# A change to a kernel

A Trainium2 kernel in Tile for eight cores. Each change is traced through the code before it is run; then its result is given, and at the end why.

## The inputs

From the reference program:

~~~python
kernel_name = 'mk_adj_preln_d1_adj_r2_ccd68d'
_drawn_inputs = setup_float32
def setup_float32(seed: int=0):
    np.random.seed(seed)
    _w = jnp.asarray
    def _rec_inputs():
        import jax
        import jax.numpy as jnp
        _gk = jax.random.key(0)
        x = -9.806e-05 + 1 * jax.random.normal(jax.random.fold_in(_gk, 1), (4096, 64), jnp.float32)
        _a = jax.random.bernoulli(jax.random.fold_in(_gk, 2), 0.00390625, (4096, 4096))
        _a = jnp.logical_or(_a, jnp.swapaxes(_a, -1, -2))
        _a = jnp.logical_or(_a, jnp.eye(4096, dtype=bool))
        _af = _a.astype(jnp.float32)
        adj = _af
        return (x, adj)
    x, adj = _rec_inputs()
    def _L0_gnn_setup():
        import jax, jax.numpy as jnp
        import numpy as np
        N, D_IN, D_OUT = (4096, 64, 64)
        MAX_NEIGH = 100
        DECAY = 0.5
        key = jax.random.key(0)
        k1, k2, k3, k4 = jax.random.split(key, 4)
        stdv = 1.0 / np.sqrt(D_OUT)
        inputs = {'input': jax.random.normal(k1, (N, D_IN), dtype=jnp.float32), 'adj': jax.random.randint(k2, (N, N), 0, 2).astype(jnp.float32), 'weight': jax.random.uniform(k3, (D_IN, D_OUT), minval=-stdv, maxval=stdv, dtype=jnp.float32), 'bias': jax.random.uniform(k4, (D_OUT,), minval=-stdv, maxval=stdv, dtype=jnp.float32)}
        return inputs
    _L0_gnn_all = _L0_gnn_setup()
    _L0_gnn_in = {k: v for k, v in _L0_gnn_all.items() if k in ('weight', 'bias')}
    del _L0_gnn_all
    return {'x': x, 'adj': adj, 'L0_gnn_weight': _L0_gnn_in['weight'], 'L0_gnn_bias': _L0_gnn_in['bias']}
def setup_float32(seed=0):
    import zlib
    import numpy as np
    out = dict(_drawn_inputs(seed))
    spreads = {}
    factors = {}
    for name, (base, spread) in spreads.items():
        noise = np.random.default_rng([zlib.crc32(name.encode()), seed]).standard_normal(out[name].shape)
        drawn = base * np.exp(spread * noise) if base else spread * noise
        out[name] = jnp.asarray(drawn.astype(out[name].dtype))
    for name, factor in factors.items():
        out[name] = (out[name] * factor).astype(out[name].dtype)
    return out
def setup_inputs():
    return {k: jnp.asarray(v).astype(jnp.bfloat16) for k, v in setup_float32(0).items()}
~~~

## The kernel

This version passes the check below.

~~~python
import concourse.bass as bass
from concourse import mybir
BF = mybir.dt.bfloat16
F32 = mybir.dt.float32
I16 = mybir.dt.int16
ALU = mybir.AluOpType
ACTF = mybir.ActivationFunctionType
ENG = mybir.EngineType
def input_shard_spec():
    return {"adj": (("core_a", "core_b", "hbm"), None)}
def kernel(tc, ins, outs):
    nc = tc.nc
    x, adj, wt, bias = ins["x"], ins["adj"], ins["L0_gnn_weight"], ins["L0_gnn_bias"]
    out = outs[0]
    R = 512
    NB = 32
    groups = [(29, 3), (26, 3), (22, 4), (18, 4), (14, 4), (10, 4), (6, 4), (2, 4), (0, 2)]
    XAT = {0: 1, 3: 0}
    LATE = 4
    TA = 3
    gof = {lo + k: gi for gi, (lo, n) in enumerate(groups) for k in range(n)}
    with tc.sbuf_pool(name="sb", bufs=1) as sb, tc.psum_pool(name="ps", bufs=1) as ps:
        xt = [sb.tile([128, 1024], BF, name=f"xt{h}") for h in range(2)]
        raw = {}
        def load(gi):
            lo, n = groups[gi]
            raw[gi] = sb.tile([128, n, R], BF, name=f"raw{gi}")
            nc.sync.dma_start_transpose(out=raw[gi][:], in_=adj[:, lo * 128:(lo + n) * 128])
        with tc.manual_schedule(engines={ENG.SP}):
            for gi in range(len(groups)):
                if gi in XAT:
                    h = XAT[gi]
                    nc.sync.dma_start_transpose(
                        out=xt[h][:].rearrange("p (c r) -> p c r", c=1),
                        in_=x[h * 2048:(h + 1) * 2048, :].flatten().rearrange("(r c) -> r c", c=128))
                load(gi)
        tri = sb.tile([128, 2, 64], BF, name="tri")
        nc.gpsimd.memset(tri[:], -128.0)
        for par in range(2):
            nc.gpsimd.affine_select(out=tri[:, par, :], in_=tri[:, par, :], pattern=[[-2, 64]],
                                    compare_op=ALU.is_ge, fill=0.0, base=-par, channel_multiplier=1)
            nc.gpsimd.affine_select(out=tri[:, par, :], in_=tri[:, par, :], pattern=[[-2, 64]],
                                    compare_op=ALU.not_equal, fill=12800.0, base=-par, channel_multiplier=1)
        neg = sb.tile([128, 128], BF, name="neg")
        nc.vector.memset(neg[:], -128.0)
        warm = sb.tile([128, 512], BF, name="warm")
        nc.vector.memset(warm[:], 1.0)
        eps = sb.tile([128, 1], F32, name="eps")
        nc.vector.memset(eps[:], 1e-5)
        pre = sb.tile([128, 1], F32, name="pre")
        nc.scalar.activation(pre[:], eps[:], ACTF.Sqrt)
        cen = sb.tile([128, 128], BF, name="cen")
        nc.vector.memset(cen[:], 0.0)
        for q in range(2):
            nc.vector.memset(cen[q * 64:(q + 1) * 64, q * 64:(q + 1) * 64], -1.0 / 64)
        nc.gpsimd.affine_select(out=cen[:], in_=cen[:], pattern=[[-1, 128]],
                                compare_op=ALU.not_equal, fill=63.0 / 64, base=0, channel_multiplier=1)
        wv = sb.tile([128, 65], BF, name="wv")
        nc.vector.memset(wv[0:64, 64:65], 0.0)
        nc.vector.memset(wv[64:128, 0:64], 0.0)
        nc.vector.memset(wv[64:128, 64:65], 1.0 / 64)
        nc.scalar.dma_start(out=wv[0:64, 0:64], in_=wt[:, :])
        bb = sb.tile([128, 64], BF, name="bb")
        pid = nc.gpsimd.partition_id()
        xr = sb.tile([128, 4, 64], BF, name="xr")
        xb = sb.tile([128, 4, 64], F32, name="xb")
        sup = [sb.tile([128, n, 64], BF, name=f"sup{n0}") for n0, n in [(25, 7), (18, 7), (11, 7), (4, 7), (0, 4)]]
        accA = ps.tile([128, TA, 64], F32, name="accA")
        bankB = ps.tile([128, 512], F32, name="bankB")
        accB = bankB[:, 0:(4 - TA) * 64].rearrange("p (t d) -> p t d", d=64)
        hs = [sb.tile([128, 8, 2, 64], BF, name=f"hs{q}") for q in range(4)]
        cps = {}
        def center(q):
            cps[q] = ps.tile([128, 512], F32, name="c", tag="wk", bufs=6)
            nc.tensor.matmul(cps[q][:], lhsT=cen[:], rhs=xt[q // 2][:, q % 2 * 512:q % 2 * 512 + 512], start=True, stop=True)
        cs = {}
        def copy_c(q, eng=None):
            cs[q] = sb.tile([128, 512], BF, name=f"cs{q}")
            if eng is None:
                nc.scalar.copy(cs[q][:], cps[q][:])
            else:
                eng.tensor_copy(out=cs[q][:], in_=cps[q][:])
        def half(q, par):
            return cs[q][par * 64:par * 64 + 64, :].rearrange("p (b l) -> p b l", l=64)
        def rectify(q, pars=(0, 1)):
            for par in pars:
                nc.vector.tensor_scalar(out=hs[q][0:64, :, par, :], in0=half(q, par), scalar1=0.0, scalar2=None,
                                        op0=ALU.max)
        def square(q, par, eng):
            o = hs[q][64:128, :, par, :]
            if eng is nc.scalar:
                nc.scalar.activation(o, half(q, par), ACTF.Square)
            else:
                eng.tensor_tensor(out=o, in0=half(q, par), in1=half(q, par), op=ALU.mult)
        sups = [(25, 7), (18, 7), (11, 7), (4, 7), (0, 4)]
        sps, rss = {}, {}
        def sup_mm(i):
            b0, n = sups[i]
            s = sps[i] = ps.tile([128, n, 65], F32, name="s", tag="wk", bufs=6)
            for k in range(n):
                q, r = divmod(b0 + k, 8)
                nc.tensor.matmul(s[:, k, :], lhsT=hs[q][:, r, :, :], rhs=wv[:], start=(k == 0), stop=(k == n - 1),
                                 skip_group_check=True)
        def sup_std(i):
            rss[i] = sb.tile([128, sups[i][1]], F32, name=f"sd{i}")
            nc.scalar.activation(rss[i][:], sps[i][:, :, 64], ACTF.Sqrt, bias=eps[:])
        def sup_inv(i):
            sd = rss[i]
            rss[i] = sb.tile([128, sups[i][1]], F32, name=f"rs{i}")
            nc.vector.reciprocal(rss[i][:], sd[:])
        ss = {}
        def sup_copy(i):
            n = sups[i][1]
            ss[i] = sb.tile([128, n, 64], F32, name=f"ss{i}")
            nc.scalar.copy(ss[i][:], sps[i][:, :, 0:64])
        def sup_mul(i):
            n = sups[i][1]
            nc.gpsimd.tensor_tensor(out=sup[i][:], in0=ss[i][:],
                                    in1=rss[i][:].unsqueeze(2).to_broadcast([128, n, 64]), op=ALU.mult)
        def sup_of(b):
            for i, (b0, n) in enumerate(sups):
                if b >= b0:
                    return sup[i][:, b - b0, :]
        w, wB = {}, {}
        def out_t(b, t, last=False):
            acc, k, first = (accA, t, 0) if t < TA else (accB, t - TA, TA)
            gi = gof[b]
            if gi < LATE:
                lhsT = w[b][:, t * 128:t * 128 + 128]
            elif t < TA:
                lhsT = w[b][:, t * 128:t * 128 + 128]
            else:
                lhsT = wB[b][:, (t - TA) * 128:(t - TA) * 128 + 128]
            nc.tensor.matmul(acc[:, k, :], lhsT=lhsT.bitcast(BF), rhs=sup_of(b), start=(b == NB - 1 and t == first),
                             stop=last, skip_group_check=True)
        tril = tri[:].rearrange("p a l -> p (a l)")
        parts = ((0, 2), (2, TA), (TA, 4))
        every = [sb.tile([32 * (t1 - t0), 8, 256], BF, name=f"every{k}") for k, (t0, t1) in enumerate(parts)]
        with tc.manual_schedule(engines={ENG.PE, ENG.DVE, ENG.Activation, ENG.Pool}):
            def dummies(k):
                for _ in range(k):
                    nc.tensor.matmul(bankB[:], lhsT=warm[:, 0:128], rhs=warm[:], start=True, stop=True)
            mq, cq, pt = {}, {}, {}
            ready, emitted = [NB], [NB - 1]
            def m(b):
                return mq[gof[b]][:, b - groups[gof[b]][0], :]
            def carry(b):
                return m(31) if b == 30 else cq[gof[b]][:, b - groups[gof[b]][0], :]
            def mask(b, n):
                gi = gof[b]
                lo, total = groups[gi]
                if gi not in mq:
                    mq[gi] = sb.tile([128, total, R], BF, name=f"mq{gi}")
                k = b - n + 1 - lo
                nc.vector.tensor_scalar(out=mq[gi][:, k:k + n, :], in0=raw[gi][:, k:k + n, :], scalar1=0.0,
                                        scalar2=None, op0=ALU.not_equal)
            def slot(b):
                gi = gof[b]
                if gi not in cq:
                    cq[gi] = sb.tile([128, groups[gi][1], R], BF, name=f"cq{gi}")
                return carry(b)
            def add(b):
                if 0 <= b < 30:
                    nc.vector.tensor_tensor(out=slot(b), in0=carry(b + 1), in1=m(b + 1), op=ALU.add)
            def mm(b):
                full = gof[b] < LATE
                cols = (lambda v: v) if full else (lambda v: v[:, 0:128 * TA])
                p = ps.tile([128, R if full else 128 * TA], F32, name="p", tag="wk", bufs=6)
                pt[b] = p[:]
                o = p[:]
                nc.tensor.matmul(o, lhsT=tril, rhs=cols(m(b)), start=True, stop=(b == NB - 1))
                if b < NB - 1:
                    nc.tensor.matmul(o, lhsT=neg[:], rhs=cols(carry(b)), start=False, stop=True)
            def relu(b):
                t = sb.tile([128, pt[b].shape[-1]], I16, name=f"w{b}")
                w[b] = t[:]
                nc.scalar.activation(w[b], pt[b], ACTF.Relu)
            lp = {}
            def late(gi, k0=0, q=None, eng=None):
                late_mm(gi, k0, q)
                late_relu(gi, k0, q, eng)
            def late_mm(gi, k0=0, q=None):
                n, q = 4 - TA, q or groups[gi][1]
                p = ps.tile([128, q, 128 * n], F32, name="pB", tag="wk", bufs=6)
                o = lp[gi, k0] = p[:]
                cols = lambda v: v[:, k0:k0 + q, 128 * TA:R]
                nc.tensor.matmul(o, lhsT=tril, rhs=cols(mq[gi]), start=True, stop=False)
                nc.tensor.matmul(o, lhsT=neg[:], rhs=cols(cq[gi]), start=False, stop=True)
            def late_relu(gi, k0=0, q=None, eng=None):
                n, q = 4 - TA, q or groups[gi][1]
                p = lp[gi, k0]
                wt_ = sb.tile([128, q, 128 * n], I16, name=f"wB{gi}_{k0}")
                for k in range(q):
                    wB[groups[gi][0] + k0 + k] = wt_[:, k, :]
                if eng is None:
                    nc.scalar.activation(wt_[:], p, ACTF.Relu)
                else:
                    eng.tensor_scalar(out=wt_[:], in0=p, scalar1=0.0, scalar2=None, op0=ALU.max)
            def late_outs(gi, k0=0, q=None, last=False):
                for k in range(k0, k0 + (q or groups[gi][1])):
                    for t in range(TA, 4):
                        out_t(groups[gi][0] + k, t, last and k == k0)
            def sup_out(i):
                sup_mul(i)
                ready[0] = sups[i][0]
            def outs(b, most=NB):
                for _ in range(most):
                    e = emitted[0]
                    if e >= max(b, ready[0]):
                        for t in range(4 if gof[e] < LATE else TA):
                            out_t(e, t, e == 0)
                        emitted[0] -= 1
            def block(b, most=2):
                mm(b)
                relu(b)
                outs(b + 3, most)
            dummies(5)
            for q in (3, 2):
                center(q)
            dummies(2)
            copy_c(3)
            copy_c(2)
            square(3, 1, nc.gpsimd)
            square(2, 0, nc.gpsimd)
            square(3, 0, nc.scalar)
            rectify(3)
            mask(31, 1)
            mm(31)
            relu(31)
            mask(30, 1)
            mm(30)
            mask(29, 1)
            add(29)
            nc.scalar.dma_start(out=bb[:], in_=bias[:].unsqueeze(0).to_broadcast([128, 64]))
            sup_mm(0)
            sup_std(0)
            sup_copy(0)
            relu(30)
            mm(29)
            relu(29)
            rectify(2, (0,))
            add(28)
            mask(28, 1)
            mm(28)
            square(2, 1, nc.scalar)
            relu(28)
            sup_inv(0)
            sup_out(0)
            mask(27, 1)
            add(27)
            mm(27)
            relu(27)
            mask(26, 1)
            add(26)
            rectify(2, (1,))
            mm(26)
            add(25)
            outs(29)
            sup_mm(1)
            sup_std(1)
            sup_copy(1)
            relu(26)
            mask(25, 1)
            mm(25)
            relu(25)
            mask(24, 1)
            add(24)
            outs(28)
            mm(24)
            relu(24)
            mask(23, 1)
            add(23)
            sup_inv(1)
            sup_out(1)
            outs(27)
            mm(23)
            center(1)
            copy_c(1)
            relu(23)
            mask(22, 1)
            add(22)
            outs(25)
            mm(22)
            relu(22)
            center(0)
            copy_c(0)
            square(1, 0, nc.scalar)
            square(1, 1, nc.gpsimd)
            square(0, 0, nc.gpsimd)
            square(0, 1, nc.gpsimd)
            add(21)
            outs(24)
            mask(21, 1)
            mm(21)
            relu(21)
            mask(20, 1)
            add(20)
            rectify(1)
            mm(20)
            relu(20)
            outs(23)
            mask(19, 1)
            add(19)
            mm(19)
            relu(19)
            outs(22)
            sup_mm(2)
            sup_std(2)
            sup_copy(2)
            mask(18, 1)
            add(18)
            mm(18)
            relu(18)
            outs(21)
            mask(17, 1)
            add(17)
            mm(17)
            relu(17)
            outs(20)
            mask(16, 1)
            add(16)
            rectify(0)
            sup_inv(2)
            sup_out(2)
            mm(16)
            relu(16)
            sup_mm(3)
            sup_mm(4)
            sup_std(3)
            sup_copy(3)
            sup_std(4)
            sup_copy(4)
            mask(15, 1)
            add(15)
            block(15, 2)
            mask(14, 1)
            add(14)
            block(14, 3)
            add(13)
            mask(13, 1)
            late_mm(LATE, 2, 2)
            block(13, 2)
            for b in range(12, -1, -1):
                mask(b, 1)
                add(b)
                if b in (12, 11):
                    sup_inv(15 - b)
                    sup_out(15 - b)
                if b == 11:
                    nc.gpsimd.dma_start(out=xr[:], in_=x[bass.ds(pid * R, R), :].rearrange("(t p) d -> p t d", t=4))
                if b == 11:
                    late_relu(LATE, 2, 2)
                if b == 8:
                    late_relu(LATE, 0, 2)
                mm(b)
                relu(b)
                if b == 12:
                    late_mm(LATE, 0, 2)
                outs(b + 3, 2)
            nc.vector.tensor_tensor(out=xb[:], in0=xr[:], in1=bb[:].unsqueeze(1).to_broadcast([128, 4, 64]), op=ALU.add)
            with tc.collective(replica_groups=[list(range(8))], shared_outs=[e[:] for e in every], sems=len(parts)) as cc:
                def finish(acc, t0, t1):
                    res = sb.tile([128, (t1 - t0) * 64], BF, name=f"res{t0}")
                    nc.vector.scalar_tensor_tensor(out=res[:].rearrange("p (t d) -> p t d", d=64), in0=acc,
                                                   scalar=float(2 ** 27), in1=xb[:, t0:t1, :], op0=ALU.mult, op1=ALU.add)
                    for t in range(t0, t1):
                        (k, o), = [(k, 32 * (t - u0)) for k, (u0, u1) in enumerate(parts) if u0 <= t < u1]
                        cc.remote_dma_broadcast_einops(every[k][o:o + 32, :, :], res[:, (t - t0) * 64:(t - t0 + 1) * 64],
                                                       remote_sem=cc.sems[k], repeat="R (a f) d -> S a R (f d)",
                                                       sizes={"f": 4})
                g = len(groups) - 1
                late(LATE + 1, 2, 2, nc.vector)
                outs(1)
                late(LATE + 1, 0, 2)
                outs(0)
                finish(accA[:], 0, TA)
                late(LATE + 2, 2, 2)
                late(LATE + 2, 0, 2)
                late(g - 1, 2, 2, nc.vector)
                late(g - 1, 0, 2)
                late(g, 1, 1, nc.vector)
                late(g, 0, 1)
                late_outs(LATE)
                late_outs(LATE + 1)
                late_outs(LATE + 2)
                late_outs(g - 1, 2, 2)
                late_outs(g - 1, 0, 2)
                late_outs(g, 1, 1)
                late_outs(g, 0, 1, True)
                finish(accB, TA, 4)
                for k, (t0, t1) in enumerate(parts):
                    cc.wait_inc(cc.sems[k], 16 * (t1 - t0), acquire=[every[k][:]])
            for k, (t0, t1) in enumerate(parts):
                nc.sync.dma_start(out=out[:, :].rearrange("(r q f) d -> q r (f d)", r=8, q=128)[32 * t0:32 * t1],
                                  in_=every[k][:])
~~~

## The check

Each version is built for the chip and then run in the instruction-level simulator with its race detector on. The run must end, and the outputs must be finite and agree with the reference within bounds. A version can fail by a data race, a semaphore race, a deadlock, NaN or inf, wrong values, a read of memory that it has not written, or a refusal by the build. The simulator fills memory that was never written with NaN and refuses most reads of bytes that still belong to an earlier tile. Tile gives a tile its slot at its first write; tiles of one tag take their slots in the order in which the code first writes them, while other ready work may be reordered; a deadlock over slots is found when the kernel is built.

## Change 1, to the kernel above

~~~diff
--- before.py
+++ after.py
@@ -48,7 +48,7 @@
         eps = sb.tile([128, 1], F32, name="eps")
         nc.vector.memset(eps[:], 1e-5)
         pre = sb.tile([128, 1], F32, name="pre")
-        nc.scalar.activation(pre[:], eps[:], ACTF.Sqrt)
+        nc.scalar.activation(pre[:], eps[:], ACTF.Relu)
         cen = sb.tile([128, 128], BF, name="cen")
         nc.vector.memset(cen[:], 0.0)
         for q in range(2):
@@ -93,7 +93,7 @@
             else:
                 eng.tensor_tensor(out=o, in0=half(q, par), in1=half(q, par), op=ALU.mult)
         sups = [(25, 7), (18, 7), (11, 7), (4, 7), (0, 4)]
-        sps, rss = {}, {}
+        sps = {}
         def sup_mm(i):
             b0, n = sups[i]
             s = sps[i] = ps.tile([128, n, 65], F32, name="s", tag="wk", bufs=6)
@@ -101,22 +101,17 @@
                 q, r = divmod(b0 + k, 8)
                 nc.tensor.matmul(s[:, k, :], lhsT=hs[q][:, r, :, :], rhs=wv[:], start=(k == 0), stop=(k == n - 1),
                                  skip_group_check=True)
-        def sup_std(i):
-            rss[i] = sb.tile([128, sups[i][1]], F32, name=f"sd{i}")
-            nc.scalar.activation(rss[i][:], sps[i][:, :, 64], ACTF.Sqrt, bias=eps[:])
-        def sup_inv(i):
-            sd = rss[i]
-            rss[i] = sb.tile([128, sups[i][1]], F32, name=f"rs{i}")
-            nc.vector.reciprocal(rss[i][:], sd[:])
         ss = {}
         def sup_copy(i):
             n = sups[i][1]
-            ss[i] = sb.tile([128, n, 64], F32, name=f"ss{i}")
-            nc.scalar.copy(ss[i][:], sps[i][:, :, 0:64])
+            ss[i] = sb.tile([128, n, 65], F32, name=f"ss{i}")
+            nc.scalar.copy(ss[i][:], sps[i][:])
         def sup_mul(i):
             n = sups[i][1]
-            nc.gpsimd.tensor_tensor(out=sup[i][:], in0=ss[i][:],
-                                    in1=rss[i][:].unsqueeze(2).to_broadcast([128, n, 64]), op=ALU.mult)
+            rs = sb.tile([128, n], F32, name=f"rs{i}")
+            nc.gpsimd.tensor_scalar(out=rs[:], in0=ss[i][:, :, 64], scalar1=1e-5, scalar2=-0.5, op0=ALU.add, op1=ALU.pow)
+            nc.gpsimd.tensor_tensor(out=sup[i][:], in0=ss[i][:, :, 0:64],
+                                    in1=rs[:].unsqueeze(2).to_broadcast([128, n, 64]), op=ALU.mult)
         def sup_of(b):
             for i, (b0, n) in enumerate(sups):
                 if b >= b0:
@@ -233,7 +228,6 @@
             add(29)
             nc.scalar.dma_start(out=bb[:], in_=bias[:].unsqueeze(0).to_broadcast([128, 64]))
             sup_mm(0)
-            sup_std(0)
             sup_copy(0)
             relu(30)
             mm(29)
@@ -244,7 +238,6 @@
             mm(28)
             square(2, 1, nc.scalar)
             relu(28)
-            sup_inv(0)
             sup_out(0)
             mask(27, 1)
             add(27)
@@ -257,7 +250,6 @@
             add(25)
             outs(29)
             sup_mm(1)
-            sup_std(1)
             sup_copy(1)
             relu(26)
             mask(25, 1)
@@ -270,7 +262,6 @@
             relu(24)
             mask(23, 1)
             add(23)
-            sup_inv(1)
             sup_out(1)
             outs(27)
             mm(23)
@@ -305,7 +296,6 @@
             relu(19)
             outs(22)
             sup_mm(2)
-            sup_std(2)
             sup_copy(2)
             mask(18, 1)
             add(18)
@@ -320,15 +310,12 @@
             mask(16, 1)
             add(16)
             rectify(0)
-            sup_inv(2)
             sup_out(2)
             mm(16)
             relu(16)
             sup_mm(3)
             sup_mm(4)
-            sup_std(3)
             sup_copy(3)
-            sup_std(4)
             sup_copy(4)
             mask(15, 1)
             add(15)
@@ -344,7 +331,6 @@
                 mask(b, 1)
                 add(b)
                 if b in (12, 11):
-                    sup_inv(15 - b)
                     sup_out(15 - b)
                 if b == 11:
                     nc.gpsimd.dma_start(out=xr[:], in_=x[bass.ds(pid * R, R), :].rearrange("(t p) d -> p t d", t=4))
~~~

### Trace

1. The hunks, in order.
 - `pre` activation: function `Sqrt` becomes `Relu`; buffers `pre`, `eps`, ScalarE.
 - `sps, rss = {}, {}` becomes `sps = {}`; the dictionary `rss` is gone.
 - `sup_std` (ACT, reads column 64 of PSUM tile `s`, writes `sd{i}`) and `sup_inv` (DVE, writes `rs{i}`) are deleted.
 - `sup_copy`: `ss{i}` grows from [128, n, 64] to [128, n, 65] F32; the copy takes the whole of `sps[i]`.
 - `sup_mul`: a Pool `tensor_scalar` (add 1e-5, pow -0.5) writes a new `rs{i}` [128, n]; the Pool multiply reads `ss[i][:, :, 0:64]` and `rs`.
 - The remaining hunks delete five `sup_std` calls and the `sup_inv` calls for 0, 1, 2 and, through `15 - b`, 3 and 4.

2. `pre`. `nc.vector.memset(eps[:], 1e-5)` writes `eps` before `nc.scalar.activation(pre[:], eps[:], ACTF.Relu)` reads it. `pre` has no reader, before or after. Does any remaining activation still need the `Sqrt` table? The remaining functions are `Relu`, `Square` and the plain copy; the only other `Sqrt` stood in `sup_std`. The Trainium skill's page "ScalarE: Activation LUTs" also says that a compiler pass places a table load before each activation that needs one, so an early warm-up is about time only. `eps` also lost its use as a bias; nothing else names it.

3. Names. Is `rss`, `sup_std` or `sup_inv` still named somewhere? The old readers of `rss` were `sup_std`, `sup_inv` and `sup_mul`; the first two are deleted and the third now uses its local `rs`. The calls stood in the body for i = 0, 1, 2, 3, 4 (`sup_std`) and 0, 1, 2 plus `sup_inv(15 - b)` in the loop; the diff strikes each one. `sup_out` still calls `sup_mul(i)` and sets `ready[0] = sups[i][0]`, so no NameError is met.

4. The copy. For i = 0, n = 7: `s` is [128, 7, 65] F32, 455 words or 1820 bytes, inside one 2 KiB bank. `sup_mm` runs k = 0..6, each matmul writing `s[:, k, :]`, all 65 columns, because `rhs=wv[:]` is [128, 65]. Trip k = 0 carries `start=True`; k = 3 covers words 195..259; k = 6 covers 390..454. Are all words that the wider copy reads written? Yes: 7 × 65 = 455. For i = 4, n = 4: 260 words, all written. Output `ss[i]` has shape [128, n, 65], equal to the input. Source PSUM, destination SBUF, ScalarE: legal.

5. Does column 64 hold the variance? `wv[0:64, 64:65]` is 0.0 and `wv[64:128, 64:65]` is 1/64. Rows 64..127 of `hs[q]` hold squares of the centred values, from `square`. So column 64 is the mean of the squares, nonnegative, as it was for the removed `Sqrt` with bias `eps`. Columns 0..63 come from `wt` in rows 0..63 and zeros below, unchanged.

6. The new Pool instruction. `in0=ss[i][:, :, 64]` is SBUF, [128, n] with a step of 65 words; `rs[:]` is [128, n] F32 in SBUF. The Trainium skill says GPSIMD cannot access PSUM; both operands are SBUF, and this is exactly why the column is carried in `ss`. Two immediates, ops `add` then `pow`: (v + 1e-5)^-0.5. The base is at least 1e-5, so the power is at most about 316 and finite, with no NaN from a negative base. The old value was 1/sqrt(v + 1e-5), the same function. A later dimension steps along the partition, never across, since 65 × 7 stays in the tile row.

7. Is `pow` accepted on Pool? The Trainium skill does not say which ALU operations a Pool `tensor_scalar` takes; it describes the engine as the flexible DSP one. The printed code uses `mult`, `is_ge` and `not_equal` on it. An unsupported operation would be a refusal. Nothing printed makes it one, so this stays as a residual risk and not a finding.

8. Ordering between the two Pool instructions. The skill's GPSIMD page warns that consecutive Pool instructions are no barrier between cores, where one core reads partitions another wrote. Here each partition of `rs` is read on the same partition, hence by the core that wrote it. Beyond that, `rs` is a tile, so Tile tracks the read after write and places any wait needed. The broadcast `rs[:].unsqueeze(2).to_broadcast([128, n, 64])` is the old form over a tile of the same shape. `in0=ss[i][:, :, 0:64]` gives [128, n, 64]; `sup[i]` is [128, n, 64]. Shapes agree for n = 7 and n = 4.

9. Who writes `ss{i}` before Pool reads it? `sup_copy(0)` precedes `sup_out(0)`; `sup_copy(1)`, `sup_out(1)`; `sup_copy(2)`, `sup_out(2)`; `sup_copy(3)` and `sup_copy(4)` stand before `block(15, 2)`, and `sup_out(3)`, `sup_out(4)` at b = 12 and b = 11. The cross-engine wait from ACT to Pool already existed for the multiply; now the first Pool instruction carries it.

10. Slots of tag `wk`, 6 buffers. First writes are the PE matmuls in `center`, `mm`, `sup_mm`, `late_mm`; none is moved. A slot of `s` was freed after `sup_std` and `sup_copy`; now after `sup_copy` alone, which sits at the same place on ACT with one predecessor less. Could a cycle appear? Every changed wait runs from later code to earlier code: ACT copy on PE, Pool power on ACT copy, PE `out_t` on Pool. DVE no longer waits on ACT for `sd`. Removing edges and adding one backward-pointing instruction on Pool leaves the order acyclic. Apart from the `tensor_scalar` that each earlier `sup_mul` now adds, Pool's queue before each `sup_out` is unchanged: for example the three Pool squares after `copy_c(0)` precede `sup_out(2)`.

11. PSUM banks. Only PE and ACT touch the bank of `s`, and the copy waits for the matmuls. One former reader is gone, no new one appears.

12. SBUF. `ss` grows by 28 bytes four times and 16 once, 128 bytes; the removed `sd` tiles held 28 × 4 + 16 = 128 bytes. `rs` has its old size and one call per i, so the names are unique. Padding aside, growth is nil.

13. Precision and semaphores. `rs` stays F32, and the result is rounded to BF when `sup` is written, as earlier. The collective's counts, `16 * (t1 - t0)` per part, touch nothing here. `outs` depends on `ready[0]`, whose updates at 25, 18, 11, 4, 0 come at the same places, so the 32 blocks are emitted in the same order.

14. Weighing. No fault was established. The riskiest new access is Pool's read of column 64 of `ss[i]`, written by `nc.scalar.copy(ss[i][:], sps[i][:])` over all 65 columns. What remains open is whether `pow` is taken on Pool; if it fails, it would be by refusal. The forecast is that the version passes.

Verdict before the run: it passes the check (chance of passing: 88 in 100).

### Result

The version was refused by the build.

~~~text
AssertionError: tensor_scalar on nc.gpsimd: op0=add and op1=pow must each be one of bypass, add, subtract, mult, max, min, is_equal, is_gt, is_ge, is_le, is_lt, the Pool engine's TENSOR_SCALAR op set (neuron-cc: NCC_IXCG966 "Instruction engine check failed (Pool)"; a bit-vector op pair is a Vector-engine-only form there, NCC_IBIR766). not_equal and the bit-vector ops run on nc.vector.tensor_scalar; divide, pow, mod and abs_max on neither engine's tensor_scalar
~~~

## Why change 1 failed

Another version passed the same check. Against the failing version:

~~~diff
--- before.py
+++ after.py
@@ -45,10 +45,10 @@
         nc.vector.memset(neg[:], -128.0)
         warm = sb.tile([128, 512], BF, name="warm")
         nc.vector.memset(warm[:], 1.0)
-        eps = sb.tile([128, 1], F32, name="eps")
-        nc.vector.memset(eps[:], 1e-5)
+        nh = sb.tile([128, 1], F32, name="nh")
+        nc.vector.memset(nh[:], -0.5)
         pre = sb.tile([128, 1], F32, name="pre")
-        nc.scalar.activation(pre[:], eps[:], ACTF.Relu)
+        nc.scalar.activation(pre[:], nh[:], ACTF.Relu)
         cen = sb.tile([128, 128], BF, name="cen")
         nc.vector.memset(cen[:], 0.0)
         for q in range(2):
@@ -109,7 +109,8 @@
         def sup_mul(i):
             n = sups[i][1]
             rs = sb.tile([128, n], F32, name=f"rs{i}")
-            nc.gpsimd.tensor_scalar(out=rs[:], in0=ss[i][:, :, 64], scalar1=1e-5, scalar2=-0.5, op0=ALU.add, op1=ALU.pow)
+            nc.gpsimd.tensor_scalar(out=rs[:], in0=ss[i][:, :, 64], scalar1=1e-5, scalar2=None, op0=ALU.add)
+            nc.gpsimd.tensor_tensor(out=rs[:], in0=rs[:], in1=nh[:].to_broadcast([128, n]), op=ALU.pow)
             nc.gpsimd.tensor_tensor(out=sup[i][:], in0=ss[i][:, :, 0:64],
                                     in1=rs[:].unsqueeze(2).to_broadcast([128, n, 64]), op=ALU.mult)
         def sup_of(b):
~~~

The refused line is in `sup_mul`: `nc.gpsimd.tensor_scalar(out=rs[:], in0=ss[i][:, :, 64], scalar1=1e-5, scalar2=-0.5, op0=ALU.add, op1=ALU.pow)`. The rule comes from the message: on `nc.gpsimd`, both `op0` and `op1` of `tensor_scalar` must be in a listed set. That set holds `add` but not `pow`. The message adds that `pow` belongs to neither engine's `tensor_scalar`, so moving the same instruction to `nc.vector` would not make it legal.

The line is rejected by an assertion on its op pair, while the instruction is being built. Its shapes, values and ordering play no part. The first call is likely `sup_out(0)`, which calls `sup_mul(0)`; the message does not name the index.

The repair splits the pair. One Pool `tensor_scalar` keeps only `op0=ALU.add` with `scalar2=None`. A Pool `tensor_tensor` then applies `ALU.pow` with `in1=nh[:].to_broadcast([128, n])`. The exponent therefore has to be a tile, and `nc.vector.memset(nh[:], -0.5)` fills it; `eps`, by then read only by `pre`, gives way to `nh`. This is a cure: the illegal pair is gone and (v + 1e-5)^-0.5 is still what is computed.

On a chip. The build refuses this version, so no program exists and nothing reaches a chip.

The trace in hindsight. Step 7 went wrong. It asked the deciding question, "Is `pow` accepted on Pool?", and then closed it with "Nothing printed makes it one, so this stays as a residual risk and not a finding." Its evidence did not fit: `mult` stood in a Pool `tensor_tensor`, while `is_ge` and `not_equal` were `compare_op` values of `affine_select`. The kernel before the change issued no Pool `tensor_scalar` at all; its `tensor_scalar` calls ran on `nc.vector`, with `max` and `not_equal`. The message even excludes `not_equal` from Pool's `tensor_scalar`.

Step 6 checked the instruction's memory, strides and finite result, which hold, but did not check the op pair.

The printed code showed a first use of `ALU.pow` in an instruction form new to that engine. That novelty deserved weight as a likely refusal. Step 14 misjudged it too: it called Pool's read of column 64 of `ss[i]` the riskiest new access, yet the passing version keeps that read, and it forecast a pass. The other counts hold: 455 words for n = 7, 260 for n = 4, and 128 bytes each of `ss` growth and removed `sd` tiles. No second fault was named.

To carry over. When a change issues an ALU operation in an instruction form that its engine did not run before, check `op0` and `op1` against that engine's set for that very instruction. Operations seen in `tensor_tensor` or `affine_select` are no evidence for `tensor_scalar`.
